# A change to a kernel

A Trainium2 kernel in Tile. Each change is traced through the code before it is run; then its result is given, and at the end why.

## The kernel

This version passes the check below. Parts that the changes do not touch are left out, as marked.

~~~python
import math
from collections import deque
from contextlib import ExitStack
import concourse.bass as bass
import concourse.tile as tile
from concourse import mybir
from concourse._compat import with_exitstack
F32 = mybir.dt.float32
BF = mybir.dt.bfloat16
I32 = mybir.dt.int32
U16 = mybir.dt.uint16
U32 = mybir.dt.uint32
AF = mybir.ActivationFunctionType
OP = mybir.AluOpType
AX = mybir.AxisListType
DVE = mybir.EngineType.DVE
PE = mybir.EngineType.PE
SYNC = mybir.DependencyInfo(mybir.DependencyClass.Sync, mybir.DependencyReason.DATA)
PSUM = bass.MemoryType.PSUM
DRAM = bass.MemoryType.DRAM
P = 128
D = 256
HEADS = 4
HD = 32
NE = 8
EPS = 1e-5
SLOPE = 0.01
G = 4
RING, SHARED = (4, 6, 6), (1, 2, 2)
W = D + 1
AHEAD = 8
EARLY = 10
MSGS = 48
FEW = 4
HOTS = 3
BACK = 4
REST = 2
SHARE = (0.7, 0.5, 1.0)
@with_exitstack
def gps_kernel(ctx: ExitStack, tc: tile.TileContext, x, src, dst, wlr, bl, wq, wk, wv,
               w_out, b_out, rw, w1, b1, w2, b2, out):
    nc = tc.nc
    N = x.shape[0]
    E = src.shape[0]
    NB = (N + P - 1) // P
    tail = N - (NB - 1) * P
    EP = max(p for p in range(1, P + 1) if E % p == 0)
    EC = E // EP
    NCH = max(c for c in range(1, 6) if EC % c == 0)
    CW = EC // NCH
    NS = (E + NB * (P - 1)) // P
    groups = [(b, min(G, NB - b)) for b in range(0, NB, G)]
    falling = [(max(NB - r - G, 0), min(G, NB - r)) for r in range(0, NB, G)]
    NG = len(groups)
    NC = (NS + P - 1) // P
    FAR = 1 << 21
    NSF = (E + P - 1) // P
    NCF = (NSF + P - 1) // P
    def end_of(r, sign):
        p = 1 - math.sqrt((NB - r) / NB)
        return E * p / P + sign * (4.5 * math.sqrt(E * p * (1 - p)) / P + 1)
    due = [min(math.ceil(end_of(r + 1, 1)), NSF) for r in range(NB)]
    lowest = [sum(d <= s for d in due) for s in range(NSF)]
    lowest[-1] = NB - 2
    highest = [0] + [min([r for r in range(NB) if end_of(r + 1, -1) >= s] + [NB - 1])
                     for s in range(1, NSF)]
    def taken_at(layer):
        n = SHARED[layer]
        return [due[min(r - r % n + n, NB) - 1] for r in range(NB)]
    for layer in (0, 1):
        n, ring, at = SHARED[layer], RING[layer], taken_at(layer)
        for r in range(NB - ring):
            first = r - r % n + ring
            assert due[first - 1] >= at[r] + BACK
            for s in range(at[r] + BACK):
                highest[s] = min(highest[s], first - 1)
    for r in range(NB - 1):
        held = max(s for s in range(NSF) if highest[s] <= r)
        assert held + MSGS >= due[r] + 2 * FEW, (r, held, due[r])
    first_reuse = [max(s for s in range(NSF) if highest[s] <= r) + MSGS for r in range(NB - 1)]
    consts = ctx.enter_context(tc.tile_pool(name="consts", bufs=1))
    dram = ctx.enter_context(tc.tile_pool(name="dram", bufs=1, space=DRAM))
    edges = dram.tile([E + 2 * P, 2], I32, name="edges")
    y_tab = [dram.tile([NB * P, D], F32, name=f"y{i}") for i in range(3)]
    z_tab = [dram.tile([NB * P, D], F32, name=f"z{i}") for i in range(3)]
    xT_tab = dram.tile([P, 2, NB * P], F32, name="xT_tab")
    xa_tab = dram.tile([NB * P, D], F32, name="xa_tab")
    def rows(t, b, n):
        return t[b * P:(b + n) * P, :].rearrange("(j p) d -> p j d", p=P)
    def load_x(t, b, n):
        if b + n < NB or tail == P:
            nc.sync.dma_start(t[:, :n, :], rows(x, b, n))
            return
        nc.vector.memset(t, 0.0)
        if n > 1:
            nc.sync.dma_start(t[:, :n - 1, :], rows(x, b, n - 1))
        nc.sync.dma_start(t[:tail, n - 1, :], x[N - tail:N, :])
    def spread(t):
        return bass.AP(tensor=t.tensor, offset=t.offset,
                       ap=[[0, P], [D, t.shape[0]], [1, D]])
    diff = consts.tile([P, P], I32, name="diff")
    nc.gpsimd.iota(diff, pattern=[[1, P]], base=0, channel_multiplier=-1)
    ident = consts.tile([P, P], F32, name="ident")
    nc.vector.tensor_scalar(ident, diff, 0.0, None, op0=OP.is_equal)
    cols = consts.tile([P, P], F32, name="cols")
    nc.gpsimd.iota(cols, pattern=[[1, P]], base=0, channel_multiplier=0,
                   allow_small_or_imprecise_dtypes=True)
    ones = consts.tile([P, P], F32, name="ones")
    nc.vector.memset(ones, 1.0)
    eps = consts.tile([P, 1], F32, name="eps")
    nc.vector.memset(eps, EPS)
    bl_sb = consts.tile([P, 3, D], F32, name="bl_sb")
    bo_sb = consts.tile([P, 1, D], F32, name="bo_sb")
    m2_sb = consts.tile([P, 2, D], F32, name="m2_sb")
    wlr_sb = consts.tile([P, 3, 2, 2 * D], F32, name="wlr_sb")
    wq_sb = consts.tile([P, 2, HEADS * HD], F32, name="wq_sb")
    wk_sb = consts.tile([P, 2, HEADS * HD], F32, name="wk_sb")
    wv_sb = consts.tile([P, 2, HEADS * HD], F32, name="wv_sb")
    wo_sb = consts.tile([P, D], F32, name="wo_sb")
    slot_stack = ctx.enter_context(ExitStack())
    slotp = slot_stack.enter_context(tc.tile_pool(name="slotp", bufs=1, side="right"))
    tables = slotp.tile([33, NS], I32, name="where")
    where = tables[0:1]
    where_end = slotp.tile([1, NB], I32, name="where_end")
    other = slotp.tile([1, 1], I32, name="other")
    src_of = slotp.tile([P, NC * P], I32, name="src_of")
    dst_of = slotp.tile([P, NC * P], F32, name="dst_of")
    dst_end = slotp.tile([P, NB], F32, name="dst_end")
    def norm_stats(pool, t, n):
        st = pool.tile([P, G, nc.vector.BN_STATS_DIM], F32, name="st")
        mv = pool.tile([P, G, nc.vector.BN_AGGR_DIM], F32, name="mv")
        for j in range(n):
            nc.vector.bn_stats(st[:, j, :], t[:, j, :])
            nc.vector.bn_aggr(mv[:, j, :], st[:, j, :])
        rs = pool.tile([P, G], F32, name="rs")
        nc.scalar.activation(rs[:, :n], mv[:, :n, 1], AF.Sqrt, bias=eps)
        return mv, rs
    def normed(o, t, mv, rs, n):
        nc.vector.reciprocal(rs[:, :n], rs[:, :n])
        for j in range(n):
            nc.vector.tensor_scalar(o[:, j, :], t[:, j, :], mv[:, j, 0:1], rs[:, j:j + 1],
                                    op0=OP.subtract, op1=OP.mult)
    def linear(psum, bufs, pool, layer, w, hT, b, n):
        yz, late = None, None
        def evict(j, yz, p):
            nc.scalar.copy(yz[:, j % 2, :D], p[:, :D])
            nc.vector.tensor_add(yz[:, j % 2, D:], p[:, D:], bl_sb[:, layer, :])
            if j % 2 == 1 or j == n - 1:
                m = j % 2 + 1
                nc.sync.dma_start(rows(y_tab[layer], b + j + 1 - m, m), yz[:, :m, :D])
                nc.sync.dma_start(rows(z_tab[layer], b + j + 1 - m, m), yz[:, :m, D:])
        for j in range(n):
            if j % 2 == 0:
                yz = pool.tile([P, 2, 2 * D], F32, name="yz", tag="t_d")
            p = psum.tile([P, 2 * D], F32, name="p_mm", tag="p_mm", bufs=bufs)
# ... lines 156 to 164 left out
    with ExitStack() as first:
        sort = first.enter_context(tc.tile_pool(name="sort", bufs=1))
        work = first.enter_context(tc.tile_pool(name="work", bufs=2))
        psum = first.enter_context(tc.tile_pool(name="psum1", bufs=1, space=PSUM))
        def first_norm(b, n):
            xt = work.tile([P, G, D], F32, name="xt", bufs=4)
            load_x(xt, b, n)
            o = work.tile([P, G, D], F32, name="o_norm", bufs=3)
            normed(o, xt, *norm_stats(work, xt, n), n)
            nc.scalar.dma_start(rows(y_tab[0], b, n), o[:, :n, :])
        lowest_sb = sort.tile([1, NSF], F32, name="lowest_sb")
        highest_sb = sort.tile([1, NSF], F32, name="highest_sb")
        for t, v in ((lowest_sb, lowest), (highest_sb, highest)):
            at = 0
            while at < NSF:
                to = next((i for i in range(at, NSF) if v[i] != v[at]), NSF)
                nc.gpsimd.memset(t[:, at:to], float(v[at]))
                at = to
        blk = sort.tile([EP, EC], BF, name="blk")
        val = sort.tile([EP, EC, 2], I32, name="val")
        def blocks_of(o, t, lo):
            nc.vector.tensor_scalar(lo, t, P - 1, None, op0=OP.bitwise_and)
            nc.vector.tensor_scalar(t, t, 7, None, op0=OP.logical_shift_right)
            nc.vector.tensor_scalar(o, t, float(NB), None, op0=OP.min)
            nc.vector.scalar_tensor_tensor(t, o, float(P), lo, op0=OP.mult, op1=OP.add)
        for c in range(NCH):
            s = slice(c * CW, (c + 1) * CW)
            dst_i = work.tile([EP, CW], I32, name="dst_i", tag="t0")
            nc.sync.dma_start(dst_i, dst.rearrange("(p c) -> p c", p=EP)[:, s])
            src_i = work.tile([EP, CW], I32, name="src_i", tag="t1")
            nc.scalar.dma_start(src_i, src.rearrange("(p c) -> p c", p=EP)[:, s])
            lo = work.tile([EP, CW], I32, name="lo", tag="t2", bufs=1)
# ... lines 197 to 199 left out
        fill = sort.tile([P, 2], I32, name="fill")
# ... lines 201 to 206 left out
        nxt_i = sort.tile([EP, 1], I32, name="nxt_i")
        nc.vector.memset(nxt_i, FAR)
        nc.sync.dma_start(nxt_i[:EP - 1], dst.rearrange("(p c) -> p c", p=EP)[1:, 0:1])
        nxt = sort.tile([EP, 1], BF, name="nxt")
        nxt_lo = sort.tile([EP, 1], I32, name="nxt_lo")
        blocks_of(nxt, nxt_i, nxt_lo)
        falls = sort.tile([EP, NCH + 1], F32, name="falls")
        for c in range(NCH):
            s = slice(c * CW, min((c + 1) * CW, EC - 1))
            less = work.tile([EP, CW], BF, name="less", tag="eq")
# ... lines 217 to 220 left out
        fall = sort.tile([EP, 1], F32, name="fall")
        nc.vector.tensor_reduce(fall, falls, AX.X, OP.max)
        p_fall = psum.tile([1, 1], F32, name="p_fall", tag="p_sm")
        nc.tensor.matmul(p_fall, fall, ones[:EP, 0:1], start=True, stop=True)
        fall_i = sort.tile([1, 1], I32, name="fall_i")
# ... lines 226 to 228 left out
        def place_all():
            n_of = sort.tile([EP, NCH, NB + 1], F32, name="n_of")
            for c in range(NCH):
                for b in range(NB + 1):
                    eq = work.tile([EP, CW], BF, name="eq0", tag="eq")
                    nc.vector.tensor_scalar(eq, blk[:, c * CW:(c + 1) * CW], float(b), None,
                                            op0=OP.is_equal, op1=OP.add,
                                            accum_out=n_of[:, c, b:b + 1])
            n_all = sort.tile([EP, NB + 1], F32, name="n_all")
            if NCH == 1:
                nc.vector.tensor_copy(n_all, n_of[:, 0, :])
            for c in range(1, NCH):
                nc.vector.tensor_add(n_all, n_of[:, 0, :] if c == 1 else n_all, n_of[:, c, :])
            upper = sort.tile([P, P], F32, name="upper")
            nc.vector.tensor_scalar(upper, diff, 0.0, None, op0=OP.is_gt)
            p_tot = psum.tile([P, NB + 1], F32, name="p_tot", tag="p_sm")
            nc.tensor.matmul(p_tot, ones[:EP, :], n_all, start=True, stop=True)
            ends = sort.tile([EP, NB + 1], F32, name="ends_e")
            nc.vector.tensor_tensor_scan(ends, ones[:EP, :NB + 1], p_tot[:EP], 0.0,
                                         op0=OP.mult, op1=OP.add)
            base = [sort.tile([EP, NB + 1], F32, name=f"base{c}") for c in range(NCH)]
            nc.vector.tensor_sub(base[0], ends, p_tot[:EP])
            nc.vector.tensor_scalar(base[0], base[0], P - 1.0, None, op0=OP.add)
            p_ear = psum.tile([P, NB + 1], F32, name="p_ear", tag="p_sm")
            nc.tensor.matmul(p_ear[:EP], upper[:EP, :EP], n_all, start=True, stop=True)
# ... lines 254 to 256 left out
            ones_w = sort.tile([EP, CW], U16, name="ones_w")
            nc.vector.memset(ones_w, 1)
            for c in range(NCH):
                s = slice(c * CW, (c + 1) * CW)
                pos = work.tile([EP, CW], F32, name="pos", tag="t0")
                nc.vector.memset(pos, 0.0)
                for b in range(NB + 1):
                    eq = work.tile([EP, CW], U16, name="eq", tag="eq")
                    nc.vector.tensor_scalar(eq, blk[:, s], float(b), None, op0=OP.is_equal)
                    run = work.tile([EP, CW], F32, name="run", tag="t1")
                    nc.vector.tensor_tensor_scan(run, ones_w, eq, base[c][:, b:b + 1],
                                                 op0=OP.mult, op1=OP.add)
                    nc.vector.copy_predicated(pos, eq, run)
                at = work.tile([EP, CW], I32, name="at", tag="t2", bufs=1)
# ... lines 271 to 288 left out
        flip_i = sort.tile([P, P], I32, name="flip_i")
        nc.gpsimd.iota(flip_i, pattern=[[1, P]], base=1 - P, channel_multiplier=1)
        flip = sort.tile([P, P], F32, name="flip")
        nc.vector.tensor_scalar(flip, flip_i, 0.0, None, op0=OP.is_equal)
        ahead = sort.tile([P, NCF], F32, name="ahead")
        nc.vector.memset(ahead, float(FAR))
        row = sort.tile([1, NCF * P], F32, name="row")
        p_nc = psum.tile([NB, 1], F32, name="p_nc")
        p_nr = psum.tile([1, NB], F32, name="p_nr")
        for c in range(NCF):
            n = min(P, NSF - c * P)
            got = work.tile([P, P, 2], I32, name="got", bufs=4)
            nc.sync.dma_start(got[:n], edges[P + E - P * (c * P + n):P + E - P * P * c, :]
                              .rearrange("(q e) t -> q e t", e=P))
            blk_i = work.tile([P, 1], I32, name="blk_i")
            nc.vector.tensor_scalar(blk_i[:n], got[:n, P - 1, 1:2], 7, None,
                                    op0=OP.logical_shift_right)
            nc.vector.tensor_scalar(ahead[:n, c:c + 1], blk_i[:n], -1.0, NB - 1.0,
                                    op0=OP.mult, op1=OP.add)
            from_b = work.tile([P, 1], F32, name="from_b")
            nc.vector.tensor_scalar(from_b[:n], blk_i[:n], float(P), None, op0=OP.mult)
            got_f = work.tile([P, 2, P], F32, name="got_f")
            nc.scalar.copy(got_f[:n, 0, :], got[:n, :, 0])
            nc.vector.tensor_scalar(got_f[:n, 1, :], got[:n, :, 1], from_b[:n], None,
                                    op0=OP.subtract)
            for t, to in ((0, src_of), (1, dst_of)):
                p_t = psum.tile([P, P], F32, name="p_t", tag="p_mm", bufs=4)
                nc.tensor.matmul(p_t[:, :n], got_f[:n, t, :], flip[:n, P - n:], start=True,
                                 stop=True)
                (nc.scalar.copy if t else nc.vector.tensor_copy)(to[:, c * P:c * P + n], p_t[:, :n])
            p_row = psum.tile([1, P], F32, name="p_row", tag="p_sm")
            nc.tensor.matmul(p_row[:, :n], ahead[:n, c:c + 1], flip[:n, P - n:], start=True,
                             stop=True)
            nc.vector.tensor_copy(row[:, c * P:c * P + n], p_row[:, :n])
            past = work.tile([P, NB], F32, name="past_n")
            nc.vector.tensor_scalar(past, cols[:, :NB], ahead[:, c:c + 1], None, op0=OP.is_ge)
            for to, of, by in ((p_nc, past, ones[:, 0:1]), (p_nr, ones[:, 0:1], past)):
                nc.tensor.matmul(to, of, by, start=(c == 0), stop=(c == NCF - 1))
        nc.vector.tensor_copy(where[:, :NSF], row[:, :NSF])
        off = sort.tile([1, 3, NSF], F32, name="off")
        nc.vector.tensor_tensor(off[:, 0], row[:, :NSF], lowest_sb, OP.is_lt)
        nc.vector.tensor_tensor(off[:, 1], row[:, :NSF], highest_sb, OP.is_gt)
        nc.vector.memset(off[:, 2, NSF - 1:], 0.0)
        nc.vector.scalar_tensor_tensor(off[:, 2, :NSF - 1], row[:, :NSF - 1], 1.0, row[:, 1:NSF],
                                       op0=OP.add, op1=OP.is_lt)
        any_off = sort.tile([1, 1], F32, name="any_off")
        nc.vector.tensor_reduce(any_off, off.rearrange("p t s -> p (t s)"), AX.X, OP.max)
        nc.vector.tensor_copy(other, any_off)
        n_r = sort.tile([1, NB], I32, name="n_r")
        nc.vector.tensor_scalar(n_r, p_nr, -1.0, None, op0=OP.add)
        rounds = sort.tile([1, NB], I32, name="rounds")
        nc.vector.tensor_scalar(rounds, n_r, float((1 << 16) // MSGS + 1), None, op0=OP.mult)
        nc.vector.tensor_scalar(rounds, rounds, 16, None, op0=OP.logical_shift_right)
        nc.vector.scalar_tensor_tensor(n_r, rounds, -float(MSGS), n_r, op0=OP.mult, op1=OP.add)
        nc.vector.tensor_scalar(where_end, n_r, float(W), None, op0=OP.mult)
        end_i = sort.tile([NB, 1], I32, name="end_i")
        nc.vector.tensor_scalar(end_i, p_nc, -float(P), float(P + E), op0=OP.mult, op1=OP.add)
        end_got = sort.tile([NB, P, 2], I32, name="end_got")
        nc.gpsimd.indirect_dma_start(
            out=end_got.rearrange("p c t -> p (c t)"), out_offset=None, in_=edges,
            in_offset=bass.IndirectOffsetOnAxis(ap=end_i[:, 0:1], axis=0))
        next_b = sort.tile([P, 1], F32, name="next_b")
        nc.gpsimd.iota(next_b, pattern=[[0, 1]], base=P * (NB - 2), channel_multiplier=-P,
                       allow_small_or_imprecise_dtypes=True)
        end_f = sort.tile([NB, P], F32, name="end_f")
        nc.vector.tensor_scalar(end_f, end_got[:, :, 1], next_b[:NB], None, op0=OP.subtract)
        p_end = psum.tile([P, P], F32, name="p_end", tag="p_sm")
# ... lines 356 to 359 left out
    def slots_by_block():
        with ExitStack() as stack:
            sort = stack.enter_context(tc.tile_pool(name="sort_g", bufs=1))
            work = stack.enter_context(tc.tile_pool(name="work_g", bufs=2))
            psum = stack.enter_context(tc.tile_pool(name="psum_g", bufs=1, space=PSUM))
            NK = (E + P - 1) // P
            first_of = sort.tile([P, 1], F32, name="first_of")
            nc.gpsimd.iota(first_of, pattern=[[0, 1]], base=0, channel_multiplier=P,
                           allow_small_or_imprecise_dtypes=True)
            first_r = sort.tile([P, NB + 1], F32, name="first_r")
            nc.gpsimd.iota(first_r, pattern=[[P, NB + 1]], base=0, channel_multiplier=0,
                           allow_small_or_imprecise_dtypes=True)
            KC = (NK + P - 1) // P
            samp_i = sort.tile([P, KC], I32, name="samp_i")
# ... lines 374 to 379 left out
            samp = sort.tile([P, KC], F32, name="samp")
            nc.vector.tensor_copy(samp, samp_i)
            p_lt = psum.tile([P, 1], F32, name="p_lt", tag="p_sm")
            for c in range(KC):
                past = work.tile([P, NB + 1], F32, name="past_s", tag="past_c")
# ... lines 385 to 387 left out
            row0 = sort.tile([NB + 1, 1], F32, name="row0")
            nc.vector.tensor_scalar(row0, p_lt[:NB + 1], -1.0, 0.0, op0=OP.add, op1=OP.max)
            nc.vector.tensor_scalar(row0, row0, float(P), None, op0=OP.mult)
            row_i = sort.tile([NB + 1, 1], I32, name="row_i")
            nc.vector.tensor_scalar(row_i, row0, float(P), None, op0=OP.add)
            near = sort.tile([NB + 1, P, 2], I32, name="near")
            nc.gpsimd.indirect_dma_start(
                out=near.rearrange("p c t -> p (c t)"), out_offset=None, in_=edges,
                in_offset=bass.IndirectOffsetOnAxis(ap=row_i[:, 0:1], axis=0))
            start_c = sort.tile([P, 1], F32, name="start_c")
            nc.vector.memset(start_c, 0.0)
            near_lt = sort.tile([NB + 1, P], F32, name="near_lt")
            nc.vector.tensor_scalar(near_lt, near[:, :, 1], first_of[:NB + 1], None,
                                    op0=OP.is_lt, op1=OP.add, accum_out=start_c[:NB + 1])
            nc.vector.tensor_add(start_c[:NB + 1], start_c[:NB + 1], row0)
            turn_i = sort.tile([P, NB + 1], I32, name="turn_i")
            nc.gpsimd.iota(turn_i, pattern=[[1, NB + 1]], base=-NB, channel_multiplier=1)
            turn = sort.tile([P, NB + 1], F32, name="turn")
            nc.vector.tensor_scalar(turn, turn_i, 0.0, None, op0=OP.is_equal)
            p_st = psum.tile([P, NB + 1], F32, name="p_st", tag="p_sm")
            nc.tensor.matmul(p_st, start_c.to_broadcast([P, P]), turn, start=True, stop=True)
            starts = sort.tile([P, NB + 1], F32, name="starts")
            nc.vector.tensor_copy(starts, p_st)
            n_i = sort.tile([P, NB], I32, name="n_i")
            nc.vector.tensor_sub(n_i, starts[:, :NB], starts[:, 1:])
            nc.vector.tensor_scalar(n_i, n_i, float(P - 1), None, op0=OP.add)
            nc.vector.tensor_scalar(n_i, n_i, 7, None, op0=OP.logical_shift_right)
            slots = sort.tile([P, NB], F32, name="slots")
            nc.vector.tensor_copy(slots, n_i)
            ends = sort.tile([P, NB], F32, name="ends")
            nc.vector.tensor_tensor_scan(ends, ones[:, :NB], slots, 0.0, op0=OP.mult, op1=OP.add)
            shift = sort.tile([P, NB], F32, name="shift")
            nc.vector.tensor_sub(shift, slots, ends)
            nc.vector.scalar_tensor_tensor(shift, shift, float(P), starts[:, 1:],
                                           op0=OP.mult, op1=OP.add)
            step = sort.tile([P, NB], F32, name="step")
            nc.vector.memset(step[:, NB - 1:], float(FAR))
            nc.vector.tensor_sub(step[:, :NB - 1], shift[:, 1:], shift[:, :NB - 1])
            p_en = psum.tile([P, P], F32, name="p_en", tag="p_sm")
            nc.tensor.transpose(p_en[:NB, :], ends, ident)
            end_c = sort.tile([NB, 1], F32, name="end_c")
            nc.vector.tensor_copy(end_c, p_en[:NB, 0:1])
            for s0 in range(0, NS, 512):
                n = min(512, NS - s0)
                nums = work.tile([NB, 512], F32, name="nums", bufs=1)
                nc.gpsimd.iota(nums, pattern=[[1, 512]], base=s0, channel_multiplier=0,
                               allow_small_or_imprecise_dtypes=True)
                past = work.tile([NB, 512], F32, name="past", bufs=1)
                nc.vector.tensor_scalar(past, nums, end_c, None, op0=OP.is_ge)
                p_blk = psum.tile([1, 512], F32, name="p_blk", tag="p_sm")
                nc.tensor.matmul(p_blk, ones[:NB, 0:1], past, start=True, stop=True)
                nc.vector.tensor_scalar(where[:, s0:s0 + n], p_blk[:, :n], float(NB - 1), None,
                                        op0=OP.min)
            slot_no = sort.tile([P, NC], F32, name="slot_no")
            nc.gpsimd.iota(slot_no, pattern=[[P, NC]], base=0, channel_multiplier=1,
                           allow_small_or_imprecise_dtypes=True)
            for c in range(NC):
                past = work.tile([P, NB], F32, name="past_c")
                nc.vector.tensor_scalar(past, ends, slot_no[:, c:c + 1], None, op0=OP.is_le)
                of = work.tile([P, 2], F32, name="of")
                nc.vector.reduce_sum(of[:, 0:1], past, axis=AX.X)
                nc.vector.tensor_mul(past, past, step)
                nc.vector.reduce_sum(of[:, 1:2], past, axis=AX.X)
                nc.vector.scalar_tensor_tensor(of[:, 1:2], slot_no[:, c:c + 1], float(P), of[:, 1:2],
                                               op0=OP.mult, op1=OP.add)
                nc.vector.tensor_scalar(of[:, 1:2], of[:, 1:2], shift[:, 0:1], float(E),
                                        op0=OP.add, op1=OP.min)
                of_i = work.tile([P, 1], I32, name="of_i")
                nc.vector.tensor_scalar(of_i, of[:, 1:2], float(P), None, op0=OP.add)
                nc.vector.tensor_scalar(of[:, 0:1], of[:, 0:1], -float(P), float((NB - 1) * P),
                                        op0=OP.mult, op1=OP.add)
                got = work.tile([P, P, 2], I32, name="got")
                nc.gpsimd.indirect_dma_start(
                    out=got.rearrange("p c t -> p (c t)"), out_offset=None, in_=edges,
                    in_offset=bass.IndirectOffsetOnAxis(ap=of_i[:, 0:1], axis=0))
                got_f = work.tile([P, 2, P], F32, name="got_f")
# ... lines 464 to 466 left out
                for t, to in ((0, src_of), (1, dst_of)):
                    p_t = psum.tile([P, P], F32, name="p_t", tag="p_mm", bufs=5)
                    nc.tensor.transpose(p_t, got_f[:, t, :], ident)
                    nc.vector.tensor_copy(to[:, c * P:(c + 1) * P], p_t)
    def slot(layer, s, at, to_of, msgs, work, psum):
        w = W if layer == 0 else D
        msg = msgs[:, s % 8, :]
        nc.gpsimd.indirect_dma_start(
            out=msg[:, :D], out_offset=None, in_=y_tab[layer],
            in_offset=bass.IndirectOffsetOnAxis(ap=src_of[:, s:s + 1], axis=0))
        hot = work.tile([P, P], F32, name="hot", bufs=6)
        nc.vector.tensor_scalar(hot, cols, dst_of[:, s:s + 1], None, op0=OP.is_equal)
        p = psum.tile([P, W], F32, name="p_agg", bufs=2)
        nc.tensor.matmul(p[:, :w], hot, msg[:, :w], start=True, stop=True)
        to = to_of[:, bass.ds(at, w)]
        nc.vector.tensor_add(to, to, p[:, :w])
    def addresses(table, s, n, held, engine, pitch):
        _, at = nc.values_load_multi_w_load_instructions(
            table[0:1, s:min(s + AHEAD, n)], engines=[engine], min_val=0,
            max_val=(held - 1) * pitch, skip_runtime_bounds_check_because="clamped above")
        return at
    def finish(layer, b, n, sums, inv, work, h):
        r0 = NB - b - n
        if layer == 0:
            nc.vector.tensor_scalar(inv[:, r0:r0 + n], sums[:, :n, D], 1.0, None, op0=OP.max)
            nc.vector.reciprocal(inv[:, r0:r0 + n], inv[:, r0:r0 + n])
            m = work.tile([P, G, D], F32, name="mean", tag="t_a")
        for j in range(n):
            i = n - 1 - j
            if layer == 0:
                nc.vector.tensor_scalar(m[:, j, :], sums[:, i, :D], inv[:, r0 + i:r0 + i + 1], None,
                                        op0=OP.mult)
            else:
                nc.vector.scalar_tensor_tensor(h[:, j, :], sums[:, i, :D],
                                               inv[:, r0 + i:r0 + i + 1], h[:, j, :],
                                               op0=OP.mult, op1=OP.add)
        nc.vector.memset(sums if layer == 0 else sums[:, :n, :D], 0.0)
        if layer == 0:
            return m
        if layer == 2:
            nc.sync.dma_start(rows(z_tab[2], b, n), h[:, :n, :])
        else:
            nc.vector.scalar_tensor_tensor(h[:, :n, :], h[:, :n, :], SLOPE, h[:, :n, :],
                                           op0=OP.mult, op1=OP.max)
        return h
    def turned(t, n, work, psum, tag, banks=("p_tr", "p_sm")):
        tT = work.tile([P, 2, G * P], F32, name="turned", tag=tag)
        ps = []
        for k in range(2):
            p_tr = psum.tile([P, G * P], F32, name="p_tr", tag=banks[k], bufs=1)
# ... lines 517 to 524 left out
    def products(layer, b, n, m, h, work, psum):
        if layer == 0:
            mT = yield from turned(m, n, work, psum, "t_b")
            for j0 in range(0, n, 2):
                nj = min(2, n - j0)
                p = psum.tile([P, 2, D], F32, name="p_l", tag="p_mm", bufs=2)
# ... lines 531 to 540 left out
    class Attention:
        def __init__(self, pool):
            self.top = pool.tile([P, 1], F32, name="top")
            self.ctx = pool.tile([P, P + 1], F32, name="ctx_sum")
            self.value = [pool.tile([P, G, P + 1], F32, name=f"value{i}") for i in range(2)]
            self.turn = 0
            nc.vector.memset(self.top, -1e30)
            nc.vector.memset(self.ctx, 0.0)
            for v in self.value:
                nc.vector.memset(v[:, :, P:], 1.0)
    def first_products(b, n, a, work, psum):
        valid = min(N - b * P, n * P)
        xn = work.tile([P, G, D], F32, name="xn", tag="t_d")
# ... lines 554 to 557 left out
        p_k = psum.tile([P, G * P], F32, name="p_k", tag="p_mm", bufs=2)
# ... lines 559 to 562 left out
        new = work.tile([P, 3], F32, name="new")
# ... lines 564 to 568 left out
        p_v = psum.tile([P, G, P], F32, name="p_v", tag="p_mm", bufs=2)
# ... lines 570 to 574 left out
        eT = work.tile([P, G * P], F32, name="eT", bufs=1)
# ... lines 576 to 579 left out
        z = work.tile([P, G, D], F32, name="z0", tag="t_a")
        late = None
        for j0 in range(0, n, 2):
            nj = min(2, n - j0)
            p = psum.tile([P, 2, D], F32, name="p_z", tag="p_mm", bufs=2)
# ... lines 585 to 592 left out
        p_e = psum.tile([P, G * P], F32, name="p_e", tag="p_tr", bufs=1)
# ... lines 594 to 596 left out
        en = work.tile([P, G * P], F32, name="en", bufs=1)
        nc.scalar.copy(en[:, :n * P], p_e[:, :n * P])
        yield 0.0
        p_ctx = psum.tile([P, P + 1], F32, name="p_ctx", tag="p_sm", bufs=1)
        for j in range(n):
            r = tail if b + j == NB - 1 else P
            nc.tensor.matmul(p_ctx, en[:r, j * P:(j + 1) * P], v[:r, j, :],
                             start=(j == 0), stop=(j == n - 1))
        yield 1.0
        nc.vector.scalar_tensor_tensor(a.ctx, a.ctx, new[:, 2:3], p_ctx, op0=OP.mult, op1=OP.add)
        yield 0.0
    def context(a, work, psum):
        rsum = work.tile([P, 1], F32, name="rsum")
        nc.vector.reciprocal(rsum, a.ctx[:, P:])
        ctx_bd = work.tile([P, P], F32, name="ctx_bd", tag="hot", bufs=6)
# ... lines 612 to 616 left out
        p_ct = psum.tile([P, P], F32, name="p_ct", tag="p_sm", bufs=1)
        nc.tensor.transpose(p_ct, ctx_bd, ident)
        ctx_t = work.tile([P, P], F32, name="ctx_t", tag="hot", bufs=6)
        nc.vector.tensor_copy(ctx_t, p_ct)
        p_cw = psum.tile([P, D], F32, name="p_cw", tag="p_sm", bufs=1)
        nc.tensor.matmul(p_cw, ctx_t, wo_sb, start=True, stop=True)
        cw = work.tile([P, D], F32, name="cw", tag="eT", bufs=1)
        nc.vector.tensor_copy(cw, p_cw)
        for k in range(2):
            p_q = psum.tile([P, P], F32, name="p_q", tag="p_sm", bufs=1)
            nc.tensor.transpose(p_q, wq_sb[:, k, :], ident)
            wqT = work.tile([P, P], F32, name="wqT", tag="hot", bufs=6)
            nc.vector.tensor_copy(wqT, p_q)
            p_m = psum.tile([P, D], F32, name="p_m", tag="p_sm", bufs=1)
            nc.tensor.matmul(p_m, wqT, cw, start=True, stop=True)
            nc.vector.tensor_copy(m2_sb[:, k, :], p_m)
    def attended(b, n, work, psum):
        xT = work.tile([P, 2, G * P], F32, name="xT1", tag="t_b")
        nc.sync.dma_start(xT[:, :, :n * P], xT_tab[:, :, b * P:(b + n) * P])
        xa = work.tile([P, G, D], F32, name="xa", tag="t_a")
# ... lines 637 to 640 left out
        for j0 in range(0, n, 2):
            nj = min(2, n - j0)
            p = psum.tile([P, 2, D], F32, name="p_a", tag="p_mm", bufs=2)
# ... lines 644 to 651 left out
    def softmaxed(b, n, e):
        work, psum = e.work, e.psum
        xt = work.tile([P, G, D], F32, name="x3", tag="t_a")
        nc.sync.dma_start(xt[:, :n, :], rows(xa_tab, b, n))
        o = work.tile([P, G, D], F32, name="o3", tag="t_d")
# ... lines 657 to 660 left out
        low = work.tile([P, G], F32, name="low")
        nc.vector.tensor_reduce(low[:, :n], o[:, :n, :], AX.X, OP.max, negate=True)
        yield 0.0
        tot = work.tile([P, G], F32, name="tot")
        for j in range(n):
            ex = work.tile([P, D], F32, name="ex", bufs=1)
# ... lines 667 to 672 left out
        for j in range(n):
            nc.vector.scalar_tensor_tensor(xt[:, j, :], o[:, j, :], low[:, j:j + 1], xt[:, j, :],
                                           op0=OP.add, op1=OP.add)
            if j % 2 == 1:
                yield 0.0
# ... lines 678 to 684 left out
        p_r = psum.tile([P, G, NE], F32, name="p_r", tag="p_sm", bufs=1)
# ... lines 686 to 690 left out
        lg = work.tile([P, G, NE], F32, name="lg")
        nc.vector.tensor_copy(lg[:, :n], p_r[:, :n])
        mx = work.tile([P, G, 1], F32, name="mx")
# ... lines 694 to 697 left out
        v8 = work.tile([P, G, NE], F32, name="v8")
        i8 = work.tile([P, G, NE], U32, name="i8")
# ... lines 700 to 703 left out
        i8f = work.tile([P, G, NE], F32, name="i8f")
        nc.vector.tensor_copy(i8f[:, :n], i8[:, :n])
        den = work.tile([P, G, 1], F32, name="den")
# ... lines 707 to 710 left out
        comb = work.tile([P, G, NE], F32, name="comb")
        pick = work.tile([P, G, NE], F32, name="pick")
# ... lines 713 to 721 left out
        p_c = psum.tile([G * NE, P], F32, name="p_c", tag="p_sm", bufs=1)
        nc.tensor.transpose(p_c[:n * NE], comb[:, :n].rearrange("p j e -> p (j e)"), ident)
        yield 0.3
        combT = work.tile([G * NE, P], F32, name="combT")
        nc.scalar.copy(combT[:n * NE], p_c[:n * NE])
        yield 0.0
        for j0 in range(0, n, 2):
            nj = min(2, n - j0)
            p_b = psum.tile([P, 2, D], F32, name="p_b", tag="p_sm", bufs=1)
# ... lines 731 to 738 left out
    def store(b, n, xt):
        if b + n < NB or tail == P:
            nc.sync.dma_start(rows(out, b, n), xt[:, :n, :])
        else:
            if n > 1:
                nc.sync.dma_start(rows(out, b, n - 1), xt[:, :n - 1, :])
            nc.sync.dma_start(out[N - tail:N, :], xt[:tail, n - 1, :])
    def expert_steps(e):
        work, psum = e.work, e.psum
        before, late, head, stored = [], [], None, None
        def go_on():
            nonlocal head
            if head is None and e.ready and not e.made and not stored:
                head = softmaxed(*e.ready.popleft(), e)
            if head is None:
                return -1.0
            cost = next(head, None)
            if cost is None:
                head = None
                return 0.0
            return cost
        def weigh():
            while late:
                p, xt, comb, i, j0, m = late.pop(0)
                for j in range(j0, j0 + m):
                    nc.vector.scalar_tensor_tensor(xt[:, j, :], p[:, j - j0, :], comb[:, j, i:i + 1],
                                                   xt[:, j, :], op0=OP.mult, op1=OP.add)
        def outer(half):
            cost = 0.0
            if before:
                hT, b, n, xt, comb, i = before[0]
                j0, m = 2 * half, min(2, n - 2 * half)
                if m > 0:
                    p = psum.tile([P, 2, D], F32, name="p_y", bufs=2)
# ... lines 773 to 781 left out
        while True:
            while not e.made:
# ... lines 784 to 787 left out
                if before:
# ... lines 789 to 793 left out
                    stored = None
                elif e.last:
                    return
                else:
                    yield -1.0
            b, n, xt, tT, comb = e.made.popleft()
            for i in range(NE):
                hT = work.tile([P, 2, G * P], F32, name="hT3", tag="t_c")
                for m in range(2):
                    p_h = psum.tile([P, G * P], F32, name="p_h", tag="p_mm", bufs=2)
# ... lines 804 to 821 left out
    class Experts:
        def __init__(self, big, work, psum):
            self.work, self.psum = work, psum
            self.ready, self.made, self.last = deque(), deque(), False
            self.w1 = big.tile([P, NE, 2, D], F32, name="w1_sb")
            self.w2 = big.tile([P, NE, 2, D], F32, name="w2_sb")
            self.rw = big.tile([P, 2, NE], F32, name="rw_sb")
            nc.scalar.dma_start(self.rw, rw)
            self.b1 = big.tile([P, NE, 2], F32, name="b1_sb")
            nc.scalar.dma_start(self.b1, b1)
            self.b2 = big.tile([G * NE, G, D], F32, name="b2_sb")
# ... lines 833 to 838 left out
    def open_pool(stack, name, **kw):
        return stack.enter_context(tc.tile_pool(name=name, **{"bufs": 1, **kw}))
    def take_messages(lists, n):
        msgs = lists.tile([P, n, W], F32, name="msgs")
        nc.vector.memset(msgs[:, :, D:], 1.0)
        return msgs
    def run(steps):
        for _ in steps:
            pass
    def one_by_one():
        slots_by_block()
        with ExitStack() as stack:
            aggp = open_pool(stack, "agg")
            agg = aggp.tile([P, NB * W], F32, name="agg")
            aggv = agg.rearrange("p (b w) -> p b w", w=W)
            inv = aggp.tile([P, NB], F32, name="inv")
            nc.vector.memset(agg, 0.0)
            nc.vector.tensor_scalar(where, where, float(W), None, op0=OP.mult)
            with ExitStack() as inner:
                lists = open_pool(inner, "lists")
                work = open_pool(inner, "work2", bufs=2)
                psum = open_pool(inner, "psum2", space=PSUM)
                a = Attention(lists)
                msgs = take_messages(lists, 8)
                for layer in range(3):
                    for s in range(NS):
                        if s % AHEAD == 0:
                            at = addresses(where, s, NS, NB, DVE, W)
                        slot(layer, s, at[s % AHEAD], agg, msgs, work, psum)
                    if layer == 1:
                        context(a, work, psum)
                    for b, n in falling:
                        if layer == 0:
                            run(first_products(b, n, a, work, psum))
                        elif layer == 1:
                            run(attended(b, n, work, psum))
                        r0 = NB - b - n
                        h = work.tile([P, G, D], F32, name="h")
                        nc.sync.dma_start(h[:, :n, :], rows(z_tab[layer], b, n))
                        m = finish(layer, b, n, aggv[:, r0:r0 + n], inv, work, h)
                        if layer < 2:
                            run(products(layer, b, n, m, h, work, psum))
        with ExitStack() as inner:
            e = Experts(open_pool(inner, "big"), open_pool(inner, "work3", bufs=2),
                        open_pool(inner, "psum3", space=PSUM))
            e.ready.extend(falling)
            e.last = True
            run(expert_steps(e))
    def on_the_way():
        last = NSF
        with ExitStack() as stack:
            lists = open_pool(stack, "lists_w")
            work = open_pool(stack, "work_w", bufs=2)
            inv = lists.tile([P, NB], F32, name="inv_w")
            later = tables[32:33]
            nc.vector.tensor_scalar(later, where, 43.0, None, op0=OP.mult)
            nc.vector.tensor_scalar(later, later, 8, None, op0=OP.logical_shift_right)
            nc.vector.scalar_tensor_tensor(later, later, -float(RING[1]), where,
                                           op0=OP.mult, op1=OP.add)
            nc.vector.tensor_scalar(later, later, float(D), None, op0=OP.mult)
            nc.vector.tensor_scalar(where, where, RING[0] - 1, None, op0=OP.bitwise_and)
            nc.vector.tensor_scalar(where, where, 2.0 * D, None, op0=OP.mult)
            a = Attention(lists)
            msgs = take_messages(lists, MSGS)
            e = Experts(lists, work, None)
            stack.enter_context(tc.manual_schedule())
            for layer in range(3):
                with ExitStack() as own:
                    psum = open_pool(own, f"psum_w{layer}", space=PSUM)
                    e.psum = psum
                    on_the_way_of(layer, later if layer else where, last, work, psum, inv, msgs, a, e)
    def on_the_way_of(layer, table, last, work, psum, inv, msgs, a, e):
        ring, shared, w = RING[layer], SHARED[layer], W if layer == 0 else D
        pitch = 2 * D // shared
        acc = psum.tile([P, ring * pitch], F32, name="acc")
        products_at, evicts = f"products{layer}", f"evicts{layer}"
        flat = msgs.rearrange("p n w -> p (n w)")
        hots, ends, made_of, cleared, taken, zs, at, at_end = {}, {}, {}, {}, {}, {}, (), ()
        now, soon, later, made = None, deque(), deque(), -1
        def sums_of(r):
            return acc[:, (r % ring) * pitch:(r % ring) * pitch + w]
        def make_hots(s):
            n = min(FEW, last - s)
            hot = work.tile([P, FEW, P], F32, name="hots", bufs=HOTS + 1)
            nc.vector.tensor_tensor(
                hot[:, :n, :], cols.rearrange("p (o c) -> p o c", o=1).to_broadcast([P, n, P]),
                dst_of[:, s:s + n].rearrange("p (n o) -> p n o", o=1).to_broadcast([P, n, P]),
                OP.is_equal)
            for i in range(n):
                hots[s + i] = hot[:, i, :]
        def gather(s):
            got = nc.gpsimd.indirect_dma_start(
                out=msgs[:, s % MSGS, :D], out_offset=None, in_=y_tab[layer],
                in_offset=bass.IndirectOffsetOnAxis(ap=src_of[:, s:s + 1], axis=0))
            if s >= MSGS:
                last_reader = []
                if s % FEW == 0:
                    last_reader = [made_of[min(s - MSGS + FEW, last) - 1]]
                    last_reader += [made_of[-1 - r] for r, f in enumerate(first_reuse)
                                    if s <= f < s + FEW]
                for ins in last_reader:
                    tc.add_manual_dep(got.ins, ins.name, SYNC, reason="reads the messages before")
                tc.declare_no_dep(got.ins, group=products_at, keep=last_reader,
                                  reason="behind that of the first of these slots")
        def product(s):
            nonlocal at
            if s % AHEAD == 0:
                at = addresses(table, s, last, ring, PE, pitch)
            got = nc.tensor.matmul(acc[:, bass.ds(at[s % AHEAD], w)], hots.pop(s),
                                   msgs[:, s % MSGS, :w], start=False, stop=True,
                                   skip_group_check=True)
            ready = cleared.pop(s, [])
            for ins in ready:
                tc.add_manual_dep(got.ins, ins.name, SYNC, reason="its memory is used from here on")
# ... lines 953 to 956 left out
        def make_hot_end(r):
            ends[r] = work.tile([P, P], F32, name="hot_end", bufs=3)
            nc.vector.tensor_scalar(ends[r], cols, dst_end[:, r:r + 1], None, op0=OP.is_equal)
        def product_end(r):
            nonlocal at_end
            if r % AHEAD == 0:
                at_end = addresses(where_end, r, NB, MSGS, PE, W)
            got = nc.tensor.matmul(sums_of(r + 1), ends.pop(r),
                                   flat[:, bass.ds(at_end[r % AHEAD], w)], start=False, stop=True,
                                   skip_group_check=True)
            tc.declare_no_dep(got.ins, group=evicts,
                              reason="only blocks that are not yet taken up are added to")
            tc.add_to_no_dep_group(products_at, got.ins)
            made_of[-1 - r] = got.ins
        def take_up(r):
# ... lines 972 to 974 left out
            if layer == 0:
                if i == 0:
                    taken[g] = work.tile([P, G, D], F32, name="mean")
                nc.vector.tensor_scalar(inv[:, r:r + 1], sums_of(r)[:, D:], 1.0, None, op0=OP.max)
                nc.vector.reciprocal(inv[:, r:r + 1], inv[:, r:r + 1])
                got = nc.vector.tensor_scalar(taken[g][:, j, :], sums_of(r)[:, :D],
                                              inv[:, r:r + 1], None, op0=OP.mult)
            else:
                h = zs[g][:, j, :]
                got = nc.vector.scalar_tensor_tensor(h, sums_of(r), inv[:, r:r + 1], h,
                                                     op0=OP.mult, op1=OP.add)
            tc.add_to_no_dep_group(evicts, got.ins)
            got = nc.vector.memset(sums_of(r), 0.0)
# ... lines 988 to 995 left out
            if layer < 2:
                soon.append((-1, products(layer, b, n, taken.pop(g, h), h, work, psum)))
            else:
                nc.sync.dma_start(rows(z_tab[2], b, n), h[:, :n, :])
                e.ready.append((b, n))
        def load_z(g):
            b, n = falling[g]
            zs[g] = work.tile([P, G, D], F32, name="h", bufs=3)
            nc.sync.dma_start(zs[g][:, :n, :], rows(z_tab[layer], b, n))
        def step():
            nonlocal now, made
            while True:
                if now is None:
                    if not soon and not later:
                        return None
                    now = (soon or later).popleft()
                cost = next(now[1], None)
                if cost is None:
                    made = max(made, now[0])
                    now = None
                else:
                    return None if cost < 0 else max(cost, 0.35)
        if layer == 0:
            later.extend((g, first_products(b, n, a, work, psum))
                         for g, (b, n) in enumerate(falling))
        elif layer == 1:
            context(a, work, psum)
            later.extend((g, attended(b, n, work, psum)) for g, (b, n) in enumerate(falling))
        else:
            later.append((NG, expert_steps(e)))
        when = taken_at(layer)
        z_by = [max(due[min(g * G + G, NB) - 1 if layer == 0 else g * G] - 8, 0) for g in range(NG)]
        credit, r, g = 0.0, 0, 0
        nc.vector.memset(acc, 0.0)
        for s in range(0, HOTS * FEW, FEW):
            make_hots(s)
        for s in range(last):
            gather(s)
            if s % FEW == 0 and s + HOTS * FEW < last:
                make_hots(s + HOTS * FEW)
            product(s)
            for i in range(NB - 1):
                if due[i] == min(s + 8, last):
                    if i not in ends:
                        make_hot_end(i)
# ... lines 1041 to 1052 left out
            while credit > 0:
# ... lines 1054 to 1056 left out
                credit -= cost
        e.last = layer == 2
        while step() is not None:
            pass
# ... lines 1061 to 1069 left out
    def halves(w):
        return np.ascontiguousarray(np.swapaxes(w.reshape(2, P, *w.shape[1:]), 0, 1))
# ... lines 1072 to 1092 left out
def kernel(**inputs):
    import concourse.bacc as bacc
    from concourse.bass_utils import run_bass_kernel_spmd
    arrays = arrange(inputs)
    nc = bacc.Bacc("TRN2", target_bir_lowering=False, num_devices=1)
    args = [nc.dram_tensor(f"in_{k}", v.shape, mybir.dt.from_np(v.dtype), kind="ExternalInput").ap()
            for k, v in arrays.items()]
    out = nc.dram_tensor("out", arrays["x"].shape, F32, kind="ExternalOutput").ap()
    with tile.TileContext(nc) as tc:
        gps_kernel(tc, *args, out)
    r = run_bass_kernel_spmd(nc, [{f"in_{k}": v for k, v in arrays.items()}], core_ids=[0])
    return r.results[0]["out"]
~~~

## The check

Each version is built for the chip and then run in the instruction-level simulator with its race detector on. The run must end, and the outputs must be finite and agree with the reference within bounds. A version can fail by a data race, a semaphore race, a deadlock, NaN or inf, wrong values, a read of memory that it has not written, or a refusal by the build. The simulator fills memory that was never written with NaN and refuses most reads of bytes that still belong to an earlier tile. Tile gives a tile its slot at its first write; tiles of one tag take their slots in the order in which the code first writes them, while other ready work may be reordered; a deadlock over slots is found when the kernel is built. The race detector takes semaphore waits and drains, with what follows from them, as order. Queue order serves between TensorE's matmuls and transposes, except in the row-tile case below; on another engine it does not order a compute instruction's write after an earlier compute instruction's read, whatever the distance. It also counts as data races, when nothing orders them, two engines on one PSUM bank and 32-partition quadrant, reads included; two matmuls from different row tiles of one tiling mode into one bank and quadrant; and two Pool instructions in which different Q7 cores both read or both write the same 16 partitions, the cores being counted from each operand's start partition. A wait on an engine's compute instruction covers its earlier compute instructions. Most reads of SBUF or PSUM bytes last written under another tensor's name are refused, padding included.

## Change 1, to the kernel above

~~~diff
--- before.py
+++ after.py
@@ -57,7 +57,7 @@
     NSF = (E + P - 1) // P
     NCF = (NSF + P - 1) // P
     def end_of(r, sign):
-        p = 1 - math.sqrt((NB - r) / NB)
+        p = 1 - math.sqrt((NB - r) * P / N)
         return E * p / P + sign * (4.5 * math.sqrt(E * p * (1 - p)) / P + 1)
     due = [min(math.ceil(end_of(r + 1, 1)), NSF) for r in range(NB)]
     lowest = [sum(d <= s for d in due) for s in range(NSF)]
@@ -120,7 +120,7 @@
     slot_stack = ctx.enter_context(ExitStack())
     slotp = slot_stack.enter_context(tc.tile_pool(name="slotp", bufs=1, side="right"))
     tables = slotp.tile([33, NS], I32, name="where")
-    where = tables[0:1]
+    where, where_on = tables[0:1], tables[32:33]
     where_end = slotp.tile([1, NB], I32, name="where_end")
     other = slotp.tile([1, 1], I32, name="other")
     src_of = slotp.tile([P, NC * P], I32, name="src_of")
@@ -324,7 +324,15 @@
             nc.vector.tensor_scalar(past, cols[:, :NB], ahead[:, c:c + 1], None, op0=OP.is_ge)
             for to, of, by in ((p_nc, past, ones[:, 0:1]), (p_nr, ones[:, 0:1], past)):
                 nc.tensor.matmul(to, of, by, start=(c == 0), stop=(c == NCF - 1))
-        nc.vector.tensor_copy(where[:, :NSF], row[:, :NSF])
+        row_i = sort.tile([1, NSF], I32, name="row_i")
+        part = sort.tile([1, NSF], I32, name="part")
+        nc.vector.tensor_copy(row_i, row[:, :NSF])
+        nc.vector.tensor_scalar(part, row_i, RING[0] - 1, None, op0=OP.bitwise_and)
+        nc.vector.tensor_scalar(where[:, :NSF], part, 2.0 * D, None, op0=OP.mult)
+        nc.vector.tensor_scalar(part, row_i, 43.0, None, op0=OP.mult)
+        nc.vector.tensor_scalar(part, part, 8, None, op0=OP.logical_shift_right)
+        nc.vector.scalar_tensor_tensor(part, part, -float(RING[1]), row_i, op0=OP.mult, op1=OP.add)
+        nc.vector.tensor_scalar(where_on[:, :NSF], part, float(D), None, op0=OP.mult)
         off = sort.tile([1, 3, NSF], F32, name="off")
         nc.vector.tensor_tensor(off[:, 0], row[:, :NSF], lowest_sb, OP.is_lt)
         nc.vector.tensor_tensor(off[:, 1], row[:, :NSF], highest_sb, OP.is_gt)
@@ -890,14 +898,6 @@
             lists = open_pool(stack, "lists_w")
             work = open_pool(stack, "work_w", bufs=2)
             inv = lists.tile([P, NB], F32, name="inv_w")
-            later = tables[32:33]
-            nc.vector.tensor_scalar(later, where, 43.0, None, op0=OP.mult)
-            nc.vector.tensor_scalar(later, later, 8, None, op0=OP.logical_shift_right)
-            nc.vector.scalar_tensor_tensor(later, later, -float(RING[1]), where,
-                                           op0=OP.mult, op1=OP.add)
-            nc.vector.tensor_scalar(later, later, float(D), None, op0=OP.mult)
-            nc.vector.tensor_scalar(where, where, RING[0] - 1, None, op0=OP.bitwise_and)
-            nc.vector.tensor_scalar(where, where, 2.0 * D, None, op0=OP.mult)
             a = Attention(lists)
             msgs = take_messages(lists, MSGS)
             e = Experts(lists, work, None)
@@ -906,7 +906,7 @@
                 with ExitStack() as own:
                     psum = open_pool(own, f"psum_w{layer}", space=PSUM)
                     e.psum = psum
-                    on_the_way_of(layer, later if layer else where, last, work, psum, inv, msgs, a, e)
+                    on_the_way_of(layer, where_on if layer else where, last, work, psum, inv, msgs, a, e)
     def on_the_way_of(layer, table, last, work, psum, inv, msgs, a, e):
         ring, shared, w = RING[layer], SHARED[layer], W if layer == 0 else D
         pitch = 2 * D // shared
~~~

### Trace

1. The hunks, in order.
- Hunk 1: `end_of` computes `p = 1 - math.sqrt((NB - r) * P / N)` instead of `(NB - r) / NB`. It touches the Python lists `due`, `lowest`, `highest`, `first_reuse`, the two asserts, and through them the schedule of `on_the_way_of`.
- Hunk 2: names `where_on = tables[32:33]`, partition 32 of the existing `[33, NS]` I32 tile. No new memory.
- Hunk 3: replaces the copy into `where[:, :NSF]` with seven VectorE instructions. New tiles `row_i`, `part` (`[1, NSF]` I32, pool `sort`). Writes `where[:, :NSF]` and `where_on[:, :NSF]`.
- Hunk 4: removes from `on_the_way` the arithmetic that made `later` and rescaled `where`, over all NS columns.
- Hunk 5: layers 1 and 2 take `where_on` in place of `later`.

2. A removed instruction, for comparison. `scalar_tensor_tensor(later, later, -float(RING[1]), where, ...)` has two SBUF tensor inputs, `later` at partition 32 and `where` at partition 0. The Trainium skill, "VectorE: DVE Perf Modes", states that the compiler back end refuses a `scalar_tensor_tensor` whose SBUF inputs start on different partitions. That is at odds with a version that passes, and nothing printed resolves it; the call of `on_the_way` is in lines 1061 to 1069, left out. The change deletes that instruction. In its replacement `part` and `row_i` both start at partition 0, so the rule is met.

3. Hunk 3, operands. `row` is `[1, NCF * P]` F32, written chunk by chunk by `tensor_copy(row[:, c * P:c * P + n], p_row[:, :n])` with `n = min(P, NSF - c * P)`. The chunks cover columns 0 to NSF-1 exactly, which is what `tensor_copy(row_i, row[:, :NSF])` reads. `part` is first written by the `bitwise_and`, before any read. Both bitwise instructions are I32 to I32 with integer immediates (3 and 8). The two multiplies write I32 from an I32 input with a float immediate. `where_on[:, :NSF]` is written from one input at partition 0 into partition 32, a quadrant start; a single input gives no pair of inputs to differ. All operands are SBUF on VectorE, and the read-after-write and write-after-read pairs on `part` are whole-tile dependencies outside `tc.manual_schedule()`, which Tile tracks.

4. Hunk 3, values. `row` holds r = NB-1 - block.
- r = 0: `where` = 0, `part` = 0 >> 8 = 0, `where_on` = 0.
- r = 5: 5 & 3 = 1, `where` = 512; 215 >> 8 = 0, 5 mod 6 = 5, `where_on` = 1280.
- r = 6: `where` = 1024; 258 >> 8 = 1, 6 - 6 = 0, `where_on` = 0.
- r = 127: 3 × 512 = 1536; 5461 >> 8 = 21, 127 - 126 = 1, `where_on` = 256.

Layer 0 has `pitch` = 512 and ring 4, so `max_val` = 1536. Layers 1 and 2 have `pitch` = 256 and ring 6, so `max_val` = 1280. The values equal those of the removed code and stay within both bounds.

5. Hunks 4 and 5: does anything read columns NSF to NS-1? `addresses(table, s, last, ring, PE, pitch)` reads `table[0:1, s:min(s + AHEAD, n)]` with `last = NSF`. The highest column read is NSF-1, which hunk 3 wrote under the tile's own name. The removed instructions read `where` over all NS columns while the printed code had written only NSF of them; the new code drops that wider read. Among the waits that leave with the block are those of PE's register loads on the rescaling; the loads now depend on the writes in the first phase.

6. The other path. `slots_by_block` writes `where[:, s0:s0 + n]` for all NS columns before `one_by_one` multiplies it by W. What hunk 3 left there is overwritten first. `other` comes from `row`, not from `where`. Lines 356 to 359 are left out.

7. Space. The two tiles add 8·NSF bytes per partition to `sort`; at NSF near 1000 that is about 8 KiB. N and E are not printed, so the total cannot be formed. This remains an open risk of refusal.

8. Hunk 1, the domain. `end_of` takes `math.sqrt(E * p * (1 - p))`, so p must be at least 0, that is (NB - r)·P ≤ N. Both callers pass `r + 1` for r in `range(NB)`, so the argument runs from 1 to NB. At 1: (NB-1)·P = N - tail < N because tail ≥ 1, so p > 0. At NB: p = 1, the root is 0, `end_of` = E/P ± 1, and `due[NB-1]` is capped at NSF as before. The negative case, argument 0, is never called.

9. Hunk 1, direction. With N = NB·P both formulas agree and the hunk changes nothing. Otherwise N < NB·P and p falls. Block NB-1 holds only `tail` nodes, and the boundary after r blocks lies at node (NB - r)·P, so the fraction (NB - r)·P / N is the true position among N nodes. The windows `lowest` and `highest` move to earlier slots. Whether the data lies inside them is part of what decides `other`, and the choice it feeds is among the lines left out; both paths are written to give the full result.

10. Hunk 1, the asserts. First: `due[first - 1] >= at[r] + BACK`, with BACK = 4. For layer 0, `first - 1` = r + 3 and `at[r]` = `due[r]`. For layer 1 and even r, it is `due[r + 5]` against `due[r + 1]`. The tight end is large r, where `due` is capped at NSF; lower p moves `due[r]` earlier, away from the cap. At small r the slope per block grows by sqrt(P·NB/N), slightly above 1, so the gaps widen. As an illustration, N = 10000, NB = 79: p at argument 1 goes from 0.00635 to 0.00080, at argument 2 from 0.0127 to 0.0072, at argument 4 from 0.0256 to 0.0202. The step in p over three blocks is kept near 0.0194, and the margin term grows with p.

11. Second assert: `held + MSGS >= due[r] + 2 * FEW`, so `due[r] - held` ≤ 40. That difference is about twice the margin 4.5·sqrt(E·p(1-p))/P + 1, largest near p = 0.5, plus the clipping of `highest` by the rings. Shifting p by a fraction of a block leaves that maximum nearly unchanged. At the low end `highest[0]` = 0, so `max(s ... if highest[s] <= r)` is never empty. Without E and N the slack is not computed exactly.

12. The schedule under smaller `due`. `make_hot_end(i)` fires at `due[i] == min(s + 8, last)`, which never holds for `due[0]` < 8. The line `if i not in ends` is printed, but lines 1041 to 1052, with the calls of `product_end` and `take_up`, are left out. `gather` reads `made_of[-1 - r]` at slot `first_reuse[r]` = held + 48 ≥ `due[r]` + 8, which the second assert holds apart. The ring rule still clips `highest` from the new `due`, so the manual dependencies are derived from the same lists.

13. Weighing. No printed line shows a certain fault. Hunks 2 to 5 reproduce the old values on the columns that are read and remove a mixed-partition instruction. Possible faults, by rank: a refusal at build from an assert, a small `due[0]` or space in `sort`; then a race in the manual schedule under the shifted `due`. The riskiest new access is PE's load of `where_on`, closed by `tensor_scalar(where_on[:, :NSF], part, float(D), ...)` together with `last = NSF`. The version is expected to pass.

Verdict before the run: it passes the check (chance of passing: 77 in 100).

### Result

The version passed the check. It also gave the right result on a Trainium2 chip.

## Why change 1 passed

A near version read memory that it had not written, or went out of bounds:

~~~text
RuntimeError: Attempt to read data for sbuf tensor where_90 (id: 19) accessed memory that's partially uninitialized
~~~

From that version to this one:

~~~diff
--- before.py
+++ after.py
@@ -121,5 +121,5 @@
     slotp = slot_stack.enter_context(tc.tile_pool(name="slotp", bufs=1, side="right"))
     tables = slotp.tile([33, NS], I32, name="where")
-    where = tables[0:1]
+    where, where_on = tables[0:1], tables[32:33]
     where_end = slotp.tile([1, NB], I32, name="where_end")
     other = slotp.tile([1, 1], I32, name="other")
@@ -325,5 +325,13 @@
             for to, of, by in ((p_nc, past, ones[:, 0:1]), (p_nr, ones[:, 0:1], past)):
                 nc.tensor.matmul(to, of, by, start=(c == 0), stop=(c == NCF - 1))
-        nc.vector.tensor_copy(where[:, :NSF], row[:, :NSF])
+        row_i = sort.tile([1, NSF], I32, name="row_i")
+        part = sort.tile([1, NSF], I32, name="part")
+        nc.vector.tensor_copy(row_i, row[:, :NSF])
+        nc.vector.tensor_scalar(part, row_i, RING[0] - 1, None, op0=OP.bitwise_and)
+        nc.vector.tensor_scalar(where[:, :NSF], part, 2.0 * D, None, op0=OP.mult)
+        nc.vector.tensor_scalar(part, row_i, 43.0, None, op0=OP.mult)
+        nc.vector.tensor_scalar(part, part, 8, None, op0=OP.logical_shift_right)
+        nc.vector.scalar_tensor_tensor(part, part, -float(RING[1]), row_i, op0=OP.mult, op1=OP.add)
+        nc.vector.tensor_scalar(where_on[:, :NSF], part, float(D), None, op0=OP.mult)
         off = sort.tile([1, 3, NSF], F32, name="off")
         nc.vector.tensor_tensor(off[:, 0], row[:, :NSF], lowest_sb, OP.is_lt)
@@ -891,12 +899,4 @@
             work = open_pool(stack, "work_w", bufs=2)
             inv = lists.tile([P, NB], F32, name="inv_w")
-            later = tables[32:33]
-            nc.vector.tensor_scalar(later, where, 43.0, None, op0=OP.mult)
-            nc.vector.tensor_scalar(later, later, 8, None, op0=OP.logical_shift_right)
-            nc.vector.scalar_tensor_tensor(later, later, -float(RING[1]), where,
-                                           op0=OP.mult, op1=OP.add)
-            nc.vector.tensor_scalar(later, later, float(D), None, op0=OP.mult)
-            nc.vector.tensor_scalar(where, where, RING[0] - 1, None, op0=OP.bitwise_and)
-            nc.vector.tensor_scalar(where, where, 2.0 * D, None, op0=OP.mult)
             a = Attention(lists)
             msgs = take_messages(lists, MSGS)
@@ -907,5 +907,5 @@
                     psum = open_pool(own, f"psum_w{layer}", space=PSUM)
                     e.psum = psum
-                    on_the_way_of(layer, later if layer else where, last, work, psum, inv, msgs, a, e)
+                    on_the_way_of(layer, where_on if layer else where, last, work, psum, inv, msgs, a, e)
     def on_the_way_of(layer, table, last, work, psum, inv, msgs, a, e):
         ring, shared, w = RING[layer], SHARED[layer], W if layer == 0 else D
~~~

The rule comes from the code and the message: every column of `where` that is read must have been written. `tables` is `[33, NS]`, but the first phase fills only `[:, :NSF]`. NS adds `NB * (P - 1)` to E where NSF adds `P - 1`, so NS exceeds NSF once NB ≥ 3.

The near version has the new `end_of` and keeps `tensor_scalar(later, where, 43.0, ...)` and its followers, which read all NS columns. Columns NSF to NS-1 are unwritten there, matching "where_90 ... partially uninitialized". The message names no instruction; among the printed lines, that multiply is the first on this path to read past column NSF-1.

This version computes from `row[:, :NSF]`, writes `where[:, :NSF]` and `where_on[:, :NSF]`, and `addresses` stops at `min(s + AHEAD, n)` with `last = NSF`.

The wide reads also stand in the original kernel. It likely set `other` and ran `one_by_one`, where `slots_by_block` writes all NS columns; the corrected `end_of` likely sends the run into `on_the_way`. The branch is left out.

The Trainium skill, "VectorE: DVE Perf Modes", states that the back end refuses a `scalar_tensor_tensor` whose SBUF inputs start on different partitions. The near version holds one (`later`, `where`), yet its message is a read error, so the build shown here did not make that refusal. This version no longer has that instruction.

The trace in hindsight. Step 5 decided it: "the new code drops that wider read". It did not connect this to step 9, where the changed windows likely switch the path and make that read live.

Step 3 is false in "The two multiplies": three `tensor_scalar` multiplies were added (`2.0 * D`, `43.0`, `float(D)`).

Step 10's "tight end is large r, where `due` is capped" was a guess: the assert reaches at most `due[NB - 2]`, and E is not printed. The step in `p` per block grows with r, which without the cap points to small r instead. Step 11 is false in "plus the clipping": clipping lowers `highest`, so `held` can only rise and `due[r] - held` can only shrink. Step 12 is loose on the slot: `gather` reads `made_of[-1 - r]` at the multiple of `FEW` at or below `first_reuse[r]`, up to three slots earlier. Steps 6, 9 and 12 rested on left-out lines.

The pass settles the space of step 7, both asserts and the small `due[0]` doubt for these shapes. Step 2's conflict stays unexplained.

To carry over. When a change alters the bounds that feed a run-time choice between two paths, check the path that may never have run: compare the columns each instruction reads from a shared table (NS) with those written before it on that path (NSF).
